# PSUM bank assignment and transpose placement around the last attention step and the entry into the FFN

A Trainium2 kernel in raw Bass, reviewed for correctness before it was run.

## The reference

~~~python
import numpy as np
import jax
import jax.numpy as jnp
def _softmax(x, axis=-1):
    return jax.nn.softmax(x, axis=axis)
def _gelu(x):
    return jax.nn.gelu(x, approximate=True)
def _silu(x):
    return jax.nn.silu(x)
def _sigmoid(x):
    return jax.nn.sigmoid(x)
def _layernorm(x, axis=-1, eps=1e-05):
    m = jnp.mean(x, axis=axis, keepdims=True)
    v = jnp.var(x, axis=axis, keepdims=True)
    return (x - m) / jnp.sqrt(v + eps)
def _scatter_add(tgt, idx, src, axis=0):
    return tgt.at[idx].add(src)
def _segment_sum(src, seg, n):
    return jax.ops.segment_sum(src, seg, n)
kernel_name = 'mk_xattn_ffn_d1_seqx_r8_d23dfc'
def setup_inputs(seed: int=0):
    np.random.seed(seed)
    _w = jnp.asarray
    def _rec_inputs():
        import jax
        import jax.numpy as jnp
        _rk = jax.random.key(seed)
        x = -0.0003929 + 0.9999 * jax.random.normal(jax.random.fold_in(_rk, 1), (32, 64, 512), jnp.float32)
        _lenS = 64 - jax.random.randint(jax.random.fold_in(_rk, 7), (32,), 0, max(1, 64 // 4) + 1, jnp.int32)
        _lenS2 = 64 - jax.random.randint(jax.random.fold_in(_rk, 8), (32,), 0, max(1, 64 // 4) + 1, jnp.int32)
        _ctx_4096P = jax.random.normal(jax.random.fold_in(_rk, 11), (32, 16, 512), jnp.float32)
        _ctx_4096c = jax.random.dirichlet(jax.random.fold_in(_rk, 511), 0.3 * jnp.ones((16,), jnp.float32), (32, 64))
        _ctx_4096t = jnp.einsum('bsk,bkd->bsd', _ctx_4096c, _ctx_4096P)
        _ctx_4096t = _ctx_4096t * jax.lax.rsqrt(jnp.mean(jnp.square(_ctx_4096t)) + 1e-12) * 0.953939
        ctx_4096 = 2.81802e-05 + 1.00001 * (_ctx_4096t + 0.3 * jax.random.normal(jax.random.fold_in(_rk, 611), (32, 64, 512), jnp.float32))
        return (x, ctx_4096)
    x, ctx_4096 = _rec_inputs()
    def _L0_xattn_setup():
        import jax, jax.numpy as jnp
        import numpy as np
        HID = 512
        NHEAD = 32
        NKV = 8
        HDIM = 128
        G = NHEAD // NKV
        key = jax.random.key(seed)
        ks = jax.random.split(key, 6)
        s = 0.02
        B, L = (2, 256)
        return {'query': jax.random.normal(ks[0], (B, L, HID), jnp.float32), 'kv': jax.random.normal(ks[1], (B, L, HID), jnp.float32), 'Wq': jax.random.normal(ks[2], (HID, NHEAD * HDIM), jnp.float32) * s, 'bq': jnp.zeros((NHEAD * HDIM,), jnp.float32), 'Wkv': jax.random.normal(ks[3], (HID, 2 * NKV * HDIM), jnp.float32) * s, 'bkv': jnp.zeros((2 * NKV * HDIM,), jnp.float32), 'Wo': jax.random.normal(ks[4], (NHEAD * HDIM, HID), jnp.float32) * s, 'bo': jnp.zeros((HID,), jnp.float32)}
    _L0_xattn_all = _L0_xattn_setup()
    _L0_xattn_in = {k: v for k, v in _L0_xattn_all.items() if k in ('Wq', 'bq', 'Wkv', 'bkv', 'Wo', 'bo')}
    del _L0_xattn_all
    def _L0_ffn_setup():
        import jax, jax.numpy as jnp
        import numpy as np
        HIDDEN = 512
        SPARSITY_RATIO = 0.1
        BLOCK_SIZE = max(1, int(HIDDEN * SPARSITY_RATIO * 2))
        def _block_diag_mask(h: int, block_size: int) -> jnp.ndarray:
            idx = jnp.arange(h) // block_size
            return idx[:, None] == idx[None, :]
        key = jax.random.key(seed)
        kx, kw = jax.random.split(key)
        x = jax.random.normal(kx, (8, 256, HIDDEN), dtype=jnp.float32)
        mask = _block_diag_mask(HIDDEN, BLOCK_SIZE)
        eye = jnp.eye(HIDDEN, dtype=jnp.float32)
        W = eye + 0.1 * jax.random.normal(kw, (HIDDEN, HIDDEN), dtype=jnp.float32)
        W = W * mask.astype(jnp.float32) + eye * (~mask).astype(jnp.float32)
        return {'x': x, 'W': W, 'mask': mask}
    _L0_ffn_all = _L0_ffn_setup()
    _L0_ffn_in = {k: v for k, v in _L0_ffn_all.items() if k in ('W', 'mask')}
    del _L0_ffn_all
    return {'x': x, 'ctx_4096': ctx_4096, 'L0_xattn_Wq': _L0_xattn_in['Wq'], 'L0_xattn_bq': _L0_xattn_in['bq'], 'L0_xattn_Wkv': _L0_xattn_in['Wkv'], 'L0_xattn_bkv': _L0_xattn_in['bkv'], 'L0_xattn_Wo': _L0_xattn_in['Wo'], 'L0_xattn_bo': _L0_xattn_in['bo'], 'L0_ffn_W': _L0_ffn_in['W'], 'L0_ffn_mask': _L0_ffn_in['mask']}
def reference(x, ctx_4096, L0_xattn_Wq, L0_xattn_bq, L0_xattn_Wkv, L0_xattn_bkv, L0_xattn_Wo, L0_xattn_bo, L0_ffn_W, L0_ffn_mask):
    import jax
    import jax.numpy as jnp
    def _L0_xattn_ref(query, kv, Wq, bq, Wkv, bkv, Wo, bo):
        import jax, jax.numpy as jnp
        import numpy as np
        HID = 512
        NHEAD = 32
        NKV = 8
        HDIM = 128
        G = NHEAD // NKV
        B, L, _ = query.shape
        Lk = kv.shape[1]
        scale = jnp.asarray(1.0 / np.sqrt(HDIM), query.dtype)
        q = (query @ Wq + bq).reshape(B, L, NKV, G, HDIM)
        k_, v_ = jnp.split(kv @ Wkv + bkv, 2, axis=-1)
        k = k_.reshape(B, Lk, NKV, HDIM)
        v = v_.reshape(B, Lk, NKV, HDIM)
        scores = jnp.einsum('blkgd,bmkd->bkglm', q, k) * scale
        attn = jax.nn.softmax(scores, axis=-1)
        o = jnp.einsum('bkglm,bmkd->blkgd', attn, v).reshape(B, L, NHEAD * HDIM)
        return o @ Wo + bo
    def _L0_ffn_ref(x, W, mask):
        import jax, jax.numpy as jnp
        import numpy as np
        HIDDEN = 512
        SPARSITY_RATIO = 0.1
        BLOCK_SIZE = max(1, int(HIDDEN * SPARSITY_RATIO * 2))
        def _block_diag_mask(h: int, block_size: int) -> jnp.ndarray:
            idx = jnp.arange(h) // block_size
            return idx[:, None] == idx[None, :]
        sparse_W = W * mask.astype(W.dtype)
        return jnp.einsum('bsh,oh->bso', x, sparse_W)
    x = x + _L0_xattn_ref(_layernorm(x, axis=-1), ctx_4096, L0_xattn_Wq, L0_xattn_bq, L0_xattn_Wkv, L0_xattn_bkv, L0_xattn_Wo, L0_xattn_bo)
    x = x + _L0_ffn_ref(_layernorm(x, axis=-1), L0_ffn_W, L0_ffn_mask)
    return x
_drawn_inputs = setup_inputs
def setup_inputs(seed=0):
    import zlib
    import numpy as np
    out = dict(_drawn_inputs(seed))
    spreads = {'L0_xattn_bq': (0.0, 0.8), 'L0_xattn_bkv': (0.0, 0.1), 'L0_xattn_bo': (0.0, 0.1)}
    factors = {}
    for name, (base, spread) in spreads.items():
        noise = np.random.default_rng([zlib.crc32(name.encode()), seed]).standard_normal(out[name].shape)
        drawn = base * np.exp(spread * noise) if base else spread * noise
        out[name] = jnp.asarray(drawn.astype(out[name].dtype))
    for name, factor in factors.items():
        out[name] = (out[name] * factor).astype(out[name].dtype)
    return out
~~~

## The kernel before

This version passed the check below.

Parts that the change does not touch are left out, as marked.

~~~python
from contextlib import ExitStack
import concourse.bass as bass
from concourse import mybir
F32 = mybir.dt.float32
F32R = mybir.dt.float32r
U8 = mybir.dt.uint8
ALU = mybir.AluOpType
ACT = mybir.ActivationFunctionType
AX_X = mybir.AxisListType.X
P = 128
EPS = 1e-5
def xattn_ffn(nc, x, ctxT, wq, bqkv, wkv, wo, bo, ffn_wT, ffn_maskT, out):
    TOKENS, D = x.shape
    NKV, HD, NB = bqkv.shape
    GQ = NB - 2
    L = 64
    KT = D // P
    HALVES = 2
    HT = TOKENS // HALVES
    GT = 512
    NG = HT // GT
    NT = GT // P
    HN = HT // P
    STEPS = NKV * NG
    KVW = NKV * HD
    SCALE = float(HD) ** -0.5
    FFN_ORDER = [0, 2, 3, 1]
    STAGED = [0, 1, 2, 3, 4, 7]
    assert HD == P and HALVES == 2 and NG == 2 and NT == 4 and KT == 4 and GQ == 4 and D == GQ * HD
    with ExitStack() as ctx:
        def sb(name, shape, dt=F32):
            return ctx.enter_context(nc.sbuf_tensor(name, shape, dt))
        def sem(name):
            return ctx.enter_context(nc.semaphore(name))
# ... lines 35 to 37 left out
        cT_lo = sb("cT_lo", [P, KT, HT], F32R)
        acc = sb("acc", [P, HN, D])
        wq_hi = sb("wq_hi", [P, KT, GQ * HD], F32R)
        wq_lo = sb("wq_lo", [P, KT, GQ * HD], F32R)
# ... lines 42 to 63 left out
        pT_hi = sb("pT_hi", [P, NT, 2 * P], F32R)
        pT_lo = sb("pT_lo", [P, NT, 2 * P], F32R)
        o_hi = sb("o_hi", [P, NT, GQ, 2, L], F32R)
        o_lo = sb("o_lo", [P, NT, GQ, 2, L], F32R)
        row_max = sb("row_max", [P, 16])
        row_sum = sb("row_sum", [P, 16])
        row_inv = sb("row_inv", [P, 16])
        stats = sb("stats", [P, NT, 6])
        mean, gap, var, root, guess, square, rstd = [
            sb(n, [P, NT]) for n in ("mean", "gap", "var", "root", "guess", "square", "rstd")]
        ps01 = ctx.enter_context(nc.psum_tensor("ps01", [P, 2, 512], F32))
        ps = [ctx.enter_context(nc.psum_tensor(f"ps{b}", [P, 512], F32)) for b in range(2, 6)]
        ps67 = ctx.enter_context(nc.psum_tensor("ps67", [P, 2, 512], F32))
        def bank(b):
            return ps01[:, b, :] if b < 2 else ps67[:, b - 6, :] if b >= 6 else ps[b - 2][:, :]
        B_K, B_Q, B_O, B_VT, B_V = 2, [3, 4, 5, 2], [6, 7, 0, 1], 3, 4
        S_BANKS, B_Y, B_T, B_X = [ps67, ps01], [5, 2, 3, 4], [6, 0], [7, 1, 5, 4]
        B_F = [2, 3, 0, 6]
        qkv_loaded, qkv_hi_done, qkv_ready = sem("qkv_loaded"), sem("qkv_hi_done"), sem("qkv_ready")
        wo_loaded, wo_hi_done, wo_ready = sem("wo_loaded"), sem("wo_hi_done"), sem("wo_ready")
        kv_loaded, bias_set = sem("kv_loaded"), sem("bias_set")
        kv_ready = sem("kv_ready")
        wk0_loaded, wk0_hi_done, wk0_ready, q0_half = sem("wk0_loaded"), sem("wk0_hi_done"), sem("wk0_ready"), sem("q0_half")
        ffn_loaded, ffn_masked = sem("ffn_loaded"), sem("ffn_masked")
        ffn_hi_done, ffn_ready = sem("ffn_hi_done"), sem("ffn_ready")
        x_loaded, acc_loaded, acc_ready = sem("x_loaded"), sem("acc_loaded"), sem("acc_ready")
        ctx_loaded = [sem(f"ctx_loaded{n}") for n in range(2)]
        ctx0_loaded = [sem(f"ctx0_loaded{k}") for k in range(KT)]
        ctx_hi_done, ctx_ready = sem("ctx_hi_done"), sem("ctx_ready")
        bo_loaded, ident_zero, ident_ready = sem("bo_loaded"), sem("ident_zero"), sem("ident_ready")
        spilled, rest_loaded, stored = sem("spilled"), sem("rest_loaded"), sem("stored")
        stats_done, aggr_done, var_done = sem("stats_done"), sem("aggr_done"), sem("var_done")
        root_done, newton, rstd_done = sem("root_done"), sem("newton"), sem("rstd_done")
        xn_done, xT_mm, xT_hi_done, xT_ready = sem("xn_done"), sem("xT_mm"), sem("xT_hi_done"), sem("xT_ready")
        k_mm, k_hi_done, k_ready = sem("k_mm"), sem("k_hi_done"), sem("k_ready")
        q_mm, q_hi_done, q_ready = sem("q_mm"), sem("q_hi_done"), sem("q_ready")
        vT_mm, vT_done = sem("vT_mm"), sem("vT_done")
# ... lines 101 to 105 left out
        pT_mm, pT_hi_done, pT_ready = sem("pT_mm"), sem("pT_hi_done"), sem("pT_ready")
        o_mm, o_hi_done, o_ready = sem("o_mm"), sem("o_hi_done"), sem("o_ready")
        y_mm, y_left = sem("y_mm"), sem("y_left")
        f_mm, f_added = sem("f_mm"), sem("f_added")
        x_groups = x.rearrange("(u n p) d -> u p n d", p=P, n=NT)
        out_groups = out.rearrange("(u n p) d -> u p n d", p=P, n=NT)
        ctx_tiles = ctxT.rearrange("(k p) (u t) -> k u p t", p=P, t=GT)
        wq_heads = wq.rearrange("(k p) (g n) -> g p k n", p=P, n=GQ * HD)
        wk_heads = wkv[:, 0:KVW].rearrange("(k p) (g n) -> g p k n", p=P, n=HD)
        wv_heads = wkv[:, KVW:2 * KVW].rearrange("(k p) (g n) -> g p k n", p=P, n=HD)
        wo_heads = wo.rearrange("(g h p) n -> g p h n", p=P, h=GQ)
        def f32(ap):
            return ap.bitcast(F32)
        def score_term(i, term):
            return S_BANKS[i][:, :, :].rearrange("p i (x two m) -> p (i x) two m", two=2, m=L)[:, :, term, :]
        def acc_group(n):
            return acc[:, n * NT:(n + 1) * NT, :]
        def rest(r):
            u = FFN_ORDER[r - 4]
            return wo_stage[:, :, :] if u < NG else acc_group(u - NG)
        def place(r):
            return r % 2
        def ctx_staged(r, k):
            return wo_stage[:, k, :] if r == 0 else ctx_stage[:, k % 2, :]
        block = ctx.enter_context(nc.Block())
        @block.sync
        def _(sp):
            def load_qkv(g, half):
                sp.wait_ge(qkv_ready, half * NKV + g)
                sp.dma_start(wkv_stage[:, 0, :, :], wk_heads[g]).then_inc(kv_loaded, 16)
                sp.dma_start(wkv_stage[:, 1, :, :], wv_heads[g]).then_inc(kv_loaded, 16)
                sp.dma_start(bias_stage[:, :], bqkv[g]).then_inc(kv_loaded, 16)
                sp.dma_start(wq_stage[:, :, :], wq_heads[g]).then_inc(qkv_loaded, 16)
            def load_first():
                load_x(0)
                sp.dma_start(wkv_stage[:, 0, :, :], wk_heads[0]).then_inc(wk0_loaded, 16)
                for k in range(KT):
                    sp.dma_start(ctx_staged(0, k), ctx_tiles[k, 0]).then_inc(ctx0_loaded[k], 16)
                sp.dma_start(wq_stage[:, :, :], wq_heads[0]).then_inc(qkv_loaded, 16)
                sp.dma_start(bias_stage[:, :], bqkv[0]).then_inc(kv_loaded, 16)
                sp.dma_start(wkv_stage[:, 1, :, :], wv_heads[0]).then_inc(kv_loaded, 16)
            def load_wo(g, half):
                if isinstance(g, int) and half * NKV + g == 0:
                    sp.wait_ge(ctx_ready, KT)
                else:
                    sp.wait_ge(wo_ready, half * NKV + g)
                sp.dma_start(wo_stage[:, :, :], wo_heads[g]).then_inc(wo_loaded, 16)
            def load_x(r):
                if r:
                    sp.wait_ge(xT_mm, r * NT)
                source = x_groups[r] if r < 4 else out_groups[FFN_ORDER[r - 4]]
                sp.dma_start(x_stage[:, :, :], source).then_inc(x_loaded, 16)
            def load_ctx(r, tiles=range(KT)):
# ... lines 159 to 163 left out
            def load_acc(r):
                if r >= NG:
                    sp.wait_ge(y_left, NT + (STEPS - NG + (r - NG) + 1) * NT)
                    sp.dma_start(out_groups[r - NG], acc_group(r - NG)).then_inc(spilled, 16)
                    sp.wait_ge(spilled, 16 * (r - NG + 1))
# ... lines 169 to 269 left out
        def _(act):
# ... lines 271 to 289 left out
            def roots(r):
                act.wait_ge(var_done, r + 1)
                nc.scalar.activation(root[:, :], var[:, :], ACT.Sqrt).then_inc(root_done, 1)
            def xT_hi_parts(r):
                for j in range(NT):
                    act.wait_ge(xT_mm, r * NT + (j + 1))
                    t = place(r) * NT + j
                    copy(xT_hi[:, :, t * P:(t + 1) * P],
                         bank(B_X[j]).rearrange("p (k t) -> p k t", k=KT)).then_inc(xT_hi_done, 1)
            def k_hi_part(S, G, n):
                act.wait_ge(k_mm, S + 1)
                if n == 0:
                    act.wait_ge(bias_set, G + 1)
                copy(k_parts[:, :, 0, :], bank(B_K).rearrange("p (b l) -> p b l", l=L),
                     bias_now[:, GQ:GQ + 1]).then_inc(k_hi_done, 1)
            def q_hi_part(S, h):
                act.wait_ge(q_mm, S * GQ + (h + 1))
                copy(q_hi[:, :, h, :], bank(B_Q[h]).rearrange("p (b l) -> p b l", l=L),
                     bias_now[:, h:h + 1]).then_inc(q_hi_done, 1)
            def vT_part(S):
                act.wait_ge(vT_mm, S + 1)
                copy(vT, bank(B_VT), bias_now[:, GQ + 1:GQ + 2]).then_inc(vT_done, 1)
            def v_hi_part(S):
                act.wait_ge(v_mm, S + 1)
                copy(v_hi[:, :, :], bank(B_V).rearrange("p (t d) -> p t d", d=HD)).then_inc(v_hi_done, 1)
            def score_term_out(S, i):
                act.wait_ge(s_mm, S * 2 + (i + 1))
# ... lines 317 to 323 left out
                exps(S, 0)
                v_hi_part(S)
                score_term_out(S, 1)
                exps(S, 1)
            def pT_hi_part(S, i):
                act.wait_ge(pT_mm, S * 2 + (i + 1))
                copy(pT_hi[:, :, i * P:(i + 1) * P], bank(B_T[i]).rearrange("p (t q) -> p t q", q=P)).then_inc(pT_hi_done, 1)
            def step(S, G, n, more=True, refill=None):
                if more:
                    k_hi_part(S + 1, G + 1, 1 - n)
                    q_hi_part(S + 1, 0)
                    q_hi_part(S + 1, 1)
                if n == 0:
                    wo_hi_part(G)
                for i in range(4):
                    r, b = i // 2, i % 2
                    act.wait_ge(o_mm, S * 4 + (i + 1))
                    copy(o_hi[:, 2 * r:2 * r + 2, :, b, :].rearrange("p t h l -> p (t h) l"),
                         bank(B_O[i]).rearrange("p (x l) -> p x l", l=L)).then_inc(o_hi_done, 1)
                if not more:
                    act.wait_ge(ffn_masked, 1)
                    copy(wq_hi[:, :, :], wq_stage[:, :, :]).then_inc(ffn_hi_done, 1)
                if refill is not None:
                    if refill < 4:
                        ctx_hi_parts(refill, (0, 1))
                    roots(refill)
                if more:
                    q_hi_part(S + 1, 2)
                    q_hi_part(S + 1, 3)
                    values_and_exps(S + 1)
                    if n == 0 and (refill is None or refill < 4):
                        kv_hi_parts(G + 1)
                    if refill is not None and refill < 4:
                        ctx_hi_parts(refill, (2, 3))
                    if n == 0 and (refill is None or refill < 4):
                        wq_hi_part(G + 1)
                    pT_hi_part(S + 1, 0)
                    pT_hi_part(S + 1, 1)
                if refill is not None:
                    xT_hi_parts(refill)
            act.wait_ge(wk0_loaded, 16)
            copy(wkv_hi[:, 0, :, :], wkv_stage[:, 0, :, :]).then_inc(wk0_hi_done, 1)
            ctx_hi_parts(0, (0, 1))
            roots(0)
            ctx_hi_parts(0, (2, 3))
            wq_hi_part(0)
            act.wait_ge(kv_loaded, 32)
            copy(bias_now[:, :], bias_stage[:, :]).then_inc(bias_set, 1)
            copy(wkv_hi[:, 1, :, :], wkv_stage[:, 1, :, :]).then_inc(qkv_hi_done, 1)
            xT_hi_parts(0)
            k_hi_part(0, 0, 0)
            ctx_hi_parts(1, (0, 1))
            q_hi_part(0, 0)
            roots(1)
            q_hi_part(0, 1)
            q_hi_part(0, 2)
            ctx_hi_parts(1, (2, 3))
            q_hi_part(0, 3)
            values_and_exps(0)
            pT_hi_part(0, 0)
            xT_hi_parts(1)
            pT_hi_part(0, 1)
            for half in range(HALVES):
                S0, G0 = half * STEPS, half * NKV
                with act.Fori(0, NKV - 1) as g:
                    step(S0 + g * NG, G0 + g, 0)
                    step(S0 + g * NG + 1, G0 + g, 1)
                step(S0 + (STEPS - 2), G0 + (NKV - 1), 0, refill=2 * half + 2)
                step(S0 + (STEPS - 1), G0 + (NKV - 1), 1, more=(half == 0), refill=2 * half + 3)
            for r in (6, 7):
                roots(r)
                xT_hi_parts(r)
        @block.vector
        def _(dve):
            def low(o, psum, hi, bias=None):
                if bias is None:
                    return nc.vector.tensor_tensor(o, psum, f32(hi), ALU.subtract)
                return nc.vector.scalar_tensor_tensor(out=o, in0=psum, scalar=bias, in1=f32(hi),
                                                      op0=ALU.add, op1=ALU.subtract)
            def norm_input(r):
                return x_stage[:, :, :] if r in STAGED else rest(r)
            def norm_stats(r):
                if r in STAGED:
                    dve.wait_ge(x_loaded, 16 * (STAGED.index(r) + 1))
                else:
                    dve.wait_ge(y_left, NT + (2 * STEPS - 2 + FFN_ORDER[r - 4] - NG + 1) * NT)
                for j in range(NT):
                    last = nc.vector.bn_stats(stats[:, j, :], norm_input(r)[:, j, :])
                last.then_inc(stats_done, 1)
                dve.wait_ge(stats_done, r + 1)
                nc.vector.tensor_tensor(mean[:, :], stats[:, :, 1], stats[:, :, 4], ALU.add)
                nc.vector.tensor_tensor(gap[:, :], stats[:, :, 1], stats[:, :, 4], ALU.subtract)
                nc.vector.tensor_tensor(var[:, :], stats[:, :, 2], stats[:, :, 5], ALU.add).then_inc(aggr_done, 1)
                dve.wait_ge(aggr_done, r * 2 + 1)
                nc.vector.tensor_scalar(mean[:, :], mean[:, :], 0.5, None, ALU.mult)
                nc.vector.tensor_tensor(gap[:, :], gap[:, :], gap[:, :], ALU.mult)
                nc.vector.tensor_scalar(var[:, :], var[:, :], 1.0 / D, EPS, ALU.mult, ALU.add).then_inc(aggr_done, 1)
                dve.wait_ge(aggr_done, r * 2 + 2)
                nc.vector.scalar_tensor_tensor(out=var[:, :], in0=gap[:, :], scalar=0.25, in1=var[:, :],
                                               op0=ALU.mult, op1=ALU.add).then_inc(var_done, 1)
            def normed(r):
                dve.wait_ge(root_done, r + 1)
                nc.vector.reciprocal(guess[:, :], root[:, :]).then_inc(newton, 1)
                dve.wait_ge(newton, r * 4 + 1)
                nc.vector.tensor_tensor(square[:, :], guess[:, :], guess[:, :], ALU.mult).then_inc(newton, 1)
                dve.wait_ge(newton, r * 4 + 2)
                nc.vector.tensor_tensor(square[:, :], square[:, :], var[:, :], ALU.mult).then_inc(newton, 1)
                dve.wait_ge(newton, r * 4 + 3)
                nc.vector.tensor_scalar(square[:, :], square[:, :], -0.5, 1.5, ALU.mult, ALU.add).then_inc(newton, 1)
                dve.wait_ge(newton, r * 4 + 4)
                nc.vector.tensor_tensor(rstd[:, :], guess[:, :], square[:, :], ALU.mult).then_inc(rstd_done, 1)
                dve.wait_ge(rstd_done, r + 1)
                for j in range(NT):
                    nc.vector.tensor_scalar(x_stage[:, j, :], norm_input(r)[:, j, :], mean[:, j:j + 1],
                                            rstd[:, j:j + 1], ALU.subtract, ALU.mult).then_inc(xn_done, 1)
            def xT_lo_parts(r):
                for j in range(NT):
                    dve.wait_ge(xT_hi_done, r * NT + (j + 1))
                    t = place(r) * NT + j
                    low(xT_lo[:, :, t * P:(t + 1) * P], bank(B_X[j]).rearrange("p (k t) -> p k t", k=KT),
                        xT_hi[:, :, t * P:(t + 1) * P]).then_inc(xT_ready, 1)
            def k_lo_part(S):
                dve.wait_ge(k_hi_done, S + 1)
                low(k_parts[:, :, 1, :], bank(B_K).rearrange("p (b l) -> p b l", l=L), k_parts[:, :, 0, :],
                    bias_now[:, GQ:GQ + 1]).then_inc(k_ready, 1)
            def q_lo_part(S, h):
                dve.wait_ge(q_hi_done, S * GQ + (h + 1))
                low(q_lo[:, :, h, :], bank(B_Q[h]).rearrange("p (b l) -> p b l", l=L),
                    q_hi[:, :, h, :], bias_now[:, h:h + 1]).then_inc(q_ready, 1)
            def v_lo_part(S):
                dve.wait_ge(v_hi_done, S + 1)
                low(v_lo[:, :, :], bank(B_V).rearrange("p (t d) -> p t d", d=HD), v_hi[:, :, :]).then_inc(v_ready, 1)
            def shifted_scores(S, i):
                rows = slice(8 * i, 8 * i + 8)
                n = S * 2 + (i + 1)
                dve.wait_ge(term_out, n)
                nc.vector.tensor_tensor(probs[:, i, :, :], score_term(i, 0), probs[:, i, :, :], ALU.add).then_inc(summed, 1)
                dve.wait_ge(summed, n)
                nc.vector.tensor_reduce(row_max[:, rows], probs[:, i, :, :], AX_X, ALU.max).then_inc(max_done, 1)
                dve.wait_ge(max_done, n)
                nc.vector.tensor_tensor(probs[:, i, :, :], probs[:, i, :, :],
                                        row_max[:, rows].unsqueeze(2).broadcast_to([P, 8, L]),
                                        ALU.subtract).then_inc(shifted, 1)
            def divided(S, i):
                rows = slice(8 * i, 8 * i + 8)
                n = S * 2 + (i + 1)
                dve.wait_ge(exp_done, n)
                nc.vector.tensor_reduce(row_sum[:, rows], probs[:, i, :, :], AX_X, ALU.add).then_inc(sum_done, 1)
                dve.wait_ge(sum_done, n)
                nc.vector.reciprocal(row_inv[:, rows], row_sum[:, rows]).then_inc(inv_done, 1)
                dve.wait_ge(inv_done, n)
                nc.vector.tensor_tensor(probs[:, i, :, :], probs[:, i, :, :],
                                        row_inv[:, rows].unsqueeze(2).broadcast_to([P, 8, L]),
                                        ALU.mult).then_inc(probs_ready, 1)
            def pT_lo_part(S, i):
                dve.wait_ge(pT_hi_done, S * 2 + (i + 1))
                low(pT_lo[:, :, i * P:(i + 1) * P], bank(B_T[i]).rearrange("p (t q) -> p t q", q=P),
                    pT_hi[:, :, i * P:(i + 1) * P]).then_inc(pT_ready, 1)
            def step(S, half, n, more=True, refill=None):
                if more:
                    k_lo_part(S + 1)
                    q_lo_part(S + 1, 0)
                    q_lo_part(S + 1, 1)
                for i in range(4):
                    r, b = i // 2, i % 2
                    dve.wait_ge(o_hi_done, S * 4 + (i + 1))
                    low(o_lo[:, 2 * r:2 * r + 2, :, b, :].rearrange("p t h l -> p (t h) l"),
                        bank(B_O[i]).rearrange("p (x l) -> p x l", l=L),
                        o_hi[:, 2 * r:2 * r + 2, :, b, :].rearrange("p t h l -> p (t h) l")).then_inc(o_ready, 1)
                if not more:
                    dve.wait_ge(ffn_loaded, 32)
                    nc.vector.tensor_tensor(wq_stage[:, :, :], wq_stage[:, :, :], mask_stage, ALU.mult).then_inc(ffn_masked, 1)
                if refill is not None:
                    norm_stats(refill)
                if more:
                    q_lo_part(S + 1, 2)
                    q_lo_part(S + 1, 3)
                    shifted_scores(S + 1, 0)
                if refill is not None:
                    normed(refill)
                if more:
                    divided(S + 1, 0)
                    v_lo_part(S + 1)
                    shifted_scores(S + 1, 1)
                    divided(S + 1, 1)
                dve.wait_ge(acc_ready, half * NG + n + 1)
                for j in range(NT):
                    t = n * NT + j
                    if more and j == NT - 1:
                        pT_lo_part(S + 1, 0)
                        pT_lo_part(S + 1, 1)
                    dve.wait_ge(y_mm, S * NT + (j + 1))
                    nc.vector.tensor_tensor(acc[:, t, :], bank(B_Y[j]), acc[:, t, :], ALU.add).then_inc(y_left, 1)
                if refill is not None:
                    xT_lo_parts(refill)
            def ffn_sums(r, tiles=range(NT)):
                if FFN_ORDER[r - 4] < NG:
                    dve.wait_ge(rest_loaded, 16 if r == 4 else 32)
                for j in tiles:
                    dve.wait_ge(f_mm, (r - 4) * NT + (j + 1))
                    nc.vector.tensor_tensor(rest(r)[:, j, :], bank(B_F[j]), rest(r)[:, j, :], ALU.add).then_inc(f_added, 1)
            nc.vector.memset(gap[:, :], 0.0).then_inc(y_left, NT)
            norm_stats(0)
            for k in (0, 1):
                dve.wait_ge(ctx_hi_done, k + 1)
                nc.vector.tensor_tensor(cT_lo[:, k, 0:GT], ctx_staged(0, k), f32(cT_hi[:, k, 0:GT]),
                                        ALU.subtract).then_inc(ctx_ready, 1)
            normed(0)
            dve.wait_ge(qkv_hi_done, 1)
            nc.vector.tensor_tensor(wq_lo[:, 2:KT, :], wq_stage[:, 2:KT, :], f32(wq_hi[:, 2:KT, :]),
                                    ALU.subtract).then_inc(q0_half, 1)
            xT_lo_parts(0)
            k_lo_part(0)
            norm_stats(1)
# ... lines 538 to 547 left out
            divided(0, 1)
            xT_lo_parts(1)
            pT_lo_part(0, 1)
            for half in range(HALVES):
                S0 = half * STEPS
                with dve.Fori(0, NKV - 1) as g:
                    step(S0 + g * NG, half, 0)
                    step(S0 + g * NG + 1, half, 1)
                step(S0 + (STEPS - 2), half, 0, refill=2 * half + 2)
                step(S0 + (STEPS - 1), half, 1, more=(half == 0), refill=2 * half + 3)
            norm_stats(6)
            normed(6)
            ffn_sums(4)
            xT_lo_parts(6)
            ffn_sums(5, (0, 1))
            norm_stats(7)
# ... lines 564 to 570 left out
        def _(pe):
            def product(o, pairs, between=None):
                last = 3 * len(pairs) - 1
                for n, ((a_hi, a_lo), (b_hi, b_lo)) in enumerate(pairs):
                    for i, (a, b) in enumerate(((a_hi, b_hi), (a_hi, b_lo), (a_lo, b_hi))):
                        mm = nc.tensor.matmul(o, a, b, start=(3 * n + i == 0), stop=(3 * n + i == last),
                                              skip_group_check=between is not None)
                        if between is not None and 3 * n + i < last:
                            between(3 * n + i)
                return mm
            def turn_x(r, last_y=None):
                for j in range(NT):
                    if last_y is not None and j >= 2:
                        pe.wait_ge(y_left, last_y + (1 if j == 2 else NT))
                    pe.wait_ge(xn_done, r * NT + (j + 1))
                    for k in range(KT):
                        mm = nc.tensor.transpose(bank(B_X[j])[:, k * P:(k + 1) * P], x_stage[:, j, k * P:(k + 1) * P],
                                                 ident[:, :])
                    mm.then_inc(xT_mm, 1)
            def proj_k(n):
                t = slice(n * GT, (n + 1) * GT)
                product(bank(B_K), [((wkv_hi[:, 0, k, :], wkv_lo[:, 0, k, :]), (cT_hi[:, k, t], cT_lo[:, k, t]))
                                    for k in range(KT)]).then_inc(k_mm, 1)
            def proj_q(n, h, between=None):
                t = slice(n * GT, (n + 1) * GT)
                product(bank(B_Q[h]), [((wq_hi[:, k, h * HD:(h + 1) * HD], wq_lo[:, k, h * HD:(h + 1) * HD]),
                                        (xT_hi[:, k, t], xT_lo[:, k, t])) for k in range(KT)], between).then_inc(q_mm, 1)
            def proj_v(n, between):
                t = slice(n * GT, (n + 1) * GT)
                product(bank(B_VT), [((wkv_hi[:, 1, k, :], wkv_lo[:, 1, k, :]), (cT_hi[:, k, t], cT_lo[:, k, t]))
                                     for k in range(KT)], between).then_inc(vT_mm, 1)
            def turn_v(S):
                pe.wait_ge(vT_done, S + 1)
                for j in range(NT):
                    mm = nc.tensor.transpose(bank(B_V)[:, j * P:(j + 1) * P], vT[:, j * P:(j + 1) * P], ident[:, :])
                mm.then_inc(v_mm, 1)
            def score(i, m):
                b = m // 2
                o = S_BANKS[i][:, b // 4, (b % 4) * 2 * L:(b % 4 + 1) * 2 * L]
                heads = slice(2 * i, 2 * i + 2)
                if m % 2 == 0:
                    nc.tensor.matmul(o, q_hi[:, b, heads, :].rearrange("p h l -> p (h l)"),
                                     k_parts[:, b, :, :].rearrange("p i m -> p (i m)"),
                                     start=True, stop=False, skip_group_check=True)
                else:
                    mm = nc.tensor.matmul(o[:, 0:L], q_lo[:, b, heads, :].rearrange("p h l -> p (h l)"),
                                          k_parts[:, b, 0, :], start=False, stop=True, skip_group_check=True)
                    if m == 15:
                        mm.then_inc(s_mm, 1)
            def turn_probs(S, i):
                pe.wait_ge(probs_ready, S * 2 + (i + 1))
                for c in range(NT):
                    mm = nc.tensor.transpose(bank(B_T[i])[:, c * P:(c + 1) * P],
                                             probs[:, i, 2 * c:2 * c + 2, :].rearrange("p b m -> p (b m)"),
                                             ident[:, :])
                mm.then_inc(pT_mm, 1)
            def attend(r):
                for j in (2 * r, 2 * r + 1):
                    for a, w in ((v_hi, pT_hi), (v_hi, pT_lo), (v_lo, pT_hi)):
                        for b in range(2):
                            o = bank(B_O[2 * r + b])[:, (j % 2) * 256:(j % 2) * 256 + 256]
                            mm = nc.tensor.matmul(o, a[b * L:(b + 1) * L, j, :], w[b * L:(b + 1) * L, j, :],
                                                  start=(a is v_hi and w is pT_hi), stop=(a is v_lo))
                            if j % 2 == 1 and a is v_lo:
                                mm.then_inc(o_mm, 1)
            def project_out(next_step=None, between=None):
                for j in range(NT):
                    if j == NT - 1 and next_step is not None:
                        turn_probs(next_step, 0)
                        turn_probs(next_step, 1)
                        pe.wait_ge(v_ready, next_step + 1)
                    product(bank(B_Y[j]), [((o_hi[:, j, h, :, :].rearrange("p b l -> p (b l)"),
                                             o_lo[:, j, h, :, :].rearrange("p b l -> p (b l)")),
                                            (wo_hi[:, h, :], wo_lo[:, h, :])) for h in range(GQ)],
                            between if j == 0 else None).then_inc(y_mm, 1)
            def under_q(S):
                def between(n):
                    score(0, n)
                return between
            def under_v(S):
                def between(n):
                    if n < 5:
                        score(0, 11 + n)
                    elif n == 5:
                        pe.wait_ge(q_ready, (S + 1) * GQ)
                    else:
                        score(1, n - 6)
                return between
            def under_y(S):
                def between(n):
                    if n == 2:
                        turn_v(S)
                    score(1, 5 + n)
                return between
            def step(S, G, half, n, more=True, refill=None):
                if more:
                    m = 1 - n
                    last = n == 1 and refill is not None
                    filled = 2 * half + 1 if m else 2 * half + 2 if last else 2 * half
                    if m == 0:
                        pe.wait_ge(kv_ready, G + 2)
                    pe.wait_ge(ctx_ready, (filled + 1) * KT)
                    pe.wait_ge(y_left, S * NT + 2)
                    proj_k(m)
                    pe.wait_ge(y_left, S * NT + 4)
                    if m == 0:
                        pe.wait_ge(qkv_ready, G + 2)
                    pe.wait_ge(xT_ready, (filled + 1) * NT)
                    proj_q(m, 0)
                    proj_q(m, 1)
                else:
                    pe.wait_ge(xT_ready, refill * NT)
                pe.wait_ge(pT_ready, S * 2 + 2)
                pe.wait_ge(v_ready, S + 1)
                attend(0)
                attend(1)
                if more:
                    proj_q(m, 2)
                    pe.wait_ge(k_ready, S + 2)
                    pe.wait_ge(q_ready, S * GQ + (GQ + 2))
                    pe.wait_ge(o_ready, S * 4 + 2)
                    proj_q(m, 3, under_q(S + 1))
                    pe.wait_ge(o_ready, S * 4 + 4)
                    proj_v(m, under_v(S + 1))
                else:
                    pe.wait_ge(o_ready, S * 4 + 4)
                if n == 0:
                    pe.wait_ge(wo_ready, G + 1)
                if more:
                    project_out(S + 1, under_y(S + 1))
                else:
                    project_out()
                if refill is not None:
                    turn_x(refill, S * NT + NT)
            def ffn(r, tiles=range(NT)):
                pe.wait_ge(xT_ready, (r + 1) * NT)
                for j in tiles:
                    if r > 4:
                        pe.wait_ge(f_added, (r - 5) * NT + j + 1)
                    t = slice((place(r) * NT + j) * P, (place(r) * NT + j + 1) * P)
                    product(bank(B_F[j]), [((xT_hi[:, k, t], xT_lo[:, k, t]), (wq_hi[:, k, :], wq_lo[:, k, :]))
                                           for k in range(KT)]).then_inc(f_mm, 1)
            pe.wait_ge(ident_ready, 1)
            turn_x(0)
            pe.wait_ge(wk0_ready, 1)
            pe.wait_ge(ctx_ready, KT)
            proj_k(0)
            pe.wait_ge(qkv_ready, 1)
            pe.wait_ge(q0_half, 1)
            pe.wait_ge(xT_ready, NT)
            proj_q(0, 0)
            proj_q(0, 1)
# ... lines 723 to 731 left out
            pe.wait_ge(summed, 2)
            turn_x(1)
            turn_probs(0, 1)
            for half in range(HALVES):
                S0, G0 = half * STEPS, half * NKV
                with pe.Fori(0, NKV - 1) as g:
                    step(S0 + g * NG, G0 + g, half, 0)
                    step(S0 + g * NG + 1, G0 + g, half, 1)
                step(S0 + (STEPS - 2), G0 + (NKV - 1), half, 0, refill=2 * half + 2)
                step(S0 + (STEPS - 1), G0 + (NKV - 1), half, 1, more=(half == 0), refill=2 * half + 3)
            pe.wait_ge(ffn_ready, 1)
            ffn(4)
            turn_x(6)
            ffn(5)
            ffn(6, (0, 1))
            turn_x(7)
            ffn(6, (2, 3))
            ffn(7)
def kernel(x, ctx_4096, L0_xattn_Wq, L0_xattn_bq, L0_xattn_Wkv, L0_xattn_bkv, L0_xattn_Wo, L0_xattn_bo,
# ... lines 751 to 754 left out
    B, S, D = x.shape
    HD = 128
# ... lines 757 to 771 left out
    args = {n: nc.dram_tensor(n, a.shape, mybir.dt.from_np(a.dtype), kind="ExternalInput").ap() for n, a in arrays.items()}
    out = nc.dram_tensor("out", (B * S, D), F32, kind="ExternalOutput").ap()
# ... lines 774 to 777 left out
~~~

## The change

The last attention step no longer stalls at its start for the first FFN input group to be transposed and split. That group's transposes move from the end of step 30 into step 31, between the attention product and the output projection, where the PE would otherwise wait for `o_ready`. To make room, the last step uses its own banks, `B_O_LAST` and `B_Y_LAST` = [6, 0, 2, 3]. These are disjoint from the transpose banks `B_X` = [7, 1, 5, 4], so attention and projection outputs do not collide with transposed inputs.

~~~diff
--- before.py
+++ after.py
@@ -78,8 +78,9 @@
             return ps01[:, b, :] if b < 2 else ps67[:, b - 6, :] if b >= 6 else ps[b - 2][:, :]
         B_K, B_Q, B_O, B_VT, B_V = 2, [3, 4, 5, 2], [6, 7, 0, 1], 3, 4
         S_BANKS, B_Y, B_T, B_X = [ps67, ps01], [5, 2, 3, 4], [6, 0], [7, 1, 5, 4]
         B_F = [2, 3, 0, 6]
+        B_O_LAST, B_Y_LAST = [6, 0, 2, 3], [6, 0, 2, 3]
         qkv_loaded, qkv_hi_done, qkv_ready = sem("qkv_loaded"), sem("qkv_hi_done"), sem("qkv_ready")
         wo_loaded, wo_hi_done, wo_ready = sem("wo_loaded"), sem("wo_hi_done"), sem("wo_ready")
         kv_loaded, bias_set = sem("kv_loaded"), sem("bias_set")
         kv_ready = sem("kv_ready")
@@ -126,8 +127,9 @@
         def place(r):
             return r % 2
         def ctx_staged(r, k):
             return wo_stage[:, k, :] if r == 0 else ctx_stage[:, k % 2, :]
+        LAST_REFILL = 2 * HALVES + 1
         block = ctx.enter_context(nc.Block())
         @block.sync
         def _(sp):
             def load_qkv(g, half):
@@ -338,10 +340,11 @@
                 for i in range(4):
                     r, b = i // 2, i % 2
                     act.wait_ge(o_mm, S * 4 + (i + 1))
                     copy(o_hi[:, 2 * r:2 * r + 2, :, b, :].rearrange("p t h l -> p (t h) l"),
-                         bank(B_O[i]).rearrange("p (x l) -> p x l", l=L)).then_inc(o_hi_done, 1)
+                         bank((B_O if more else B_O_LAST)[i]).rearrange("p (x l) -> p x l", l=L)).then_inc(o_hi_done, 1)
                 if not more:
+                    xT_hi_parts(refill - 1)
                     act.wait_ge(ffn_masked, 1)
                     copy(wq_hi[:, :, :], wq_stage[:, :, :]).then_inc(ffn_hi_done, 1)
                 if refill is not None:
                     if refill < 4:
@@ -358,9 +361,9 @@
                     if n == 0 and (refill is None or refill < 4):
                         wq_hi_part(G + 1)
                     pT_hi_part(S + 1, 0)
                     pT_hi_part(S + 1, 1)
-                if refill is not None:
+                if refill is not None and refill != LAST_REFILL - 1:
                     xT_hi_parts(refill)
             act.wait_ge(wk0_loaded, 16)
             copy(wkv_hi[:, 0, :, :], wkv_stage[:, 0, :, :]).then_inc(wk0_hi_done, 1)
             ctx_hi_parts(0, (0, 1))
@@ -487,11 +490,12 @@
                 for i in range(4):
                     r, b = i // 2, i % 2
                     dve.wait_ge(o_hi_done, S * 4 + (i + 1))
                     low(o_lo[:, 2 * r:2 * r + 2, :, b, :].rearrange("p t h l -> p (t h) l"),
-                        bank(B_O[i]).rearrange("p (x l) -> p x l", l=L),
+                        bank((B_O if more else B_O_LAST)[i]).rearrange("p (x l) -> p x l", l=L),
                         o_hi[:, 2 * r:2 * r + 2, :, b, :].rearrange("p t h l -> p (t h) l")).then_inc(o_ready, 1)
                 if not more:
+                    xT_lo_parts(refill - 1)
                     dve.wait_ge(ffn_loaded, 32)
                     nc.vector.tensor_tensor(wq_stage[:, :, :], wq_stage[:, :, :], mask_stage, ALU.mult).then_inc(ffn_masked, 1)
                 if refill is not None:
                     norm_stats(refill)
@@ -512,10 +516,10 @@
                     if more and j == NT - 1:
                         pT_lo_part(S + 1, 0)
                         pT_lo_part(S + 1, 1)
                     dve.wait_ge(y_mm, S * NT + (j + 1))
-                    nc.vector.tensor_tensor(acc[:, t, :], bank(B_Y[j]), acc[:, t, :], ALU.add).then_inc(y_left, 1)
-                if refill is not None:
+                    nc.vector.tensor_tensor(acc[:, t, :], bank((B_Y if more else B_Y_LAST)[j]), acc[:, t, :], ALU.add).then_inc(y_left, 1)
+                if refill is not None and refill != LAST_REFILL - 1:
                     xT_lo_parts(refill)
             def ffn_sums(r, tiles=range(NT)):
                 if FFN_ORDER[r - 4] < NG:
                     dve.wait_ge(rest_loaded, 16 if r == 4 else 32)
@@ -623,24 +627,24 @@
                     mm = nc.tensor.transpose(bank(B_T[i])[:, c * P:(c + 1) * P],
                                              probs[:, i, 2 * c:2 * c + 2, :].rearrange("p b m -> p (b m)"),
                                              ident[:, :])
                 mm.then_inc(pT_mm, 1)
-            def attend(r):
+            def attend(r, banks=B_O):
                 for j in (2 * r, 2 * r + 1):
                     for a, w in ((v_hi, pT_hi), (v_hi, pT_lo), (v_lo, pT_hi)):
                         for b in range(2):
-                            o = bank(B_O[2 * r + b])[:, (j % 2) * 256:(j % 2) * 256 + 256]
+                            o = bank(banks[2 * r + b])[:, (j % 2) * 256:(j % 2) * 256 + 256]
                             mm = nc.tensor.matmul(o, a[b * L:(b + 1) * L, j, :], w[b * L:(b + 1) * L, j, :],
                                                   start=(a is v_hi and w is pT_hi), stop=(a is v_lo))
                             if j % 2 == 1 and a is v_lo:
                                 mm.then_inc(o_mm, 1)
-            def project_out(next_step=None, between=None):
+            def project_out(next_step=None, between=None, banks=B_Y):
                 for j in range(NT):
                     if j == NT - 1 and next_step is not None:
                         turn_probs(next_step, 0)
                         turn_probs(next_step, 1)
                         pe.wait_ge(v_ready, next_step + 1)
-                    product(bank(B_Y[j]), [((o_hi[:, j, h, :, :].rearrange("p b l -> p (b l)"),
+                    product(bank(banks[j]), [((o_hi[:, j, h, :, :].rearrange("p b l -> p (b l)"),
                                              o_lo[:, j, h, :, :].rearrange("p b l -> p (b l)")),
                                             (wo_hi[:, h, :], wo_lo[:, h, :])) for h in range(GQ)],
                             between if j == 0 else None).then_inc(y_mm, 1)
             def under_q(S):
@@ -677,14 +681,14 @@
                         pe.wait_ge(qkv_ready, G + 2)
                     pe.wait_ge(xT_ready, (filled + 1) * NT)
                     proj_q(m, 0)
                     proj_q(m, 1)
-                else:
-                    pe.wait_ge(xT_ready, refill * NT)
                 pe.wait_ge(pT_ready, S * 2 + 2)
                 pe.wait_ge(v_ready, S + 1)
-                attend(0)
-                attend(1)
+                if not more:
+                    pe.wait_ge(y_left, S * NT + 3)
+                attend(0, B_O if more else B_O_LAST)
+                attend(1, B_O if more else B_O_LAST)
                 if more:
                     proj_q(m, 2)
                     pe.wait_ge(k_ready, S + 2)
                     pe.wait_ge(q_ready, S * GQ + (GQ + 2))
@@ -692,16 +696,19 @@
                     proj_q(m, 3, under_q(S + 1))
                     pe.wait_ge(o_ready, S * 4 + 4)
                     proj_v(m, under_v(S + 1))
                 else:
+                    turn_x(refill - 1, S * NT)
                     pe.wait_ge(o_ready, S * 4 + 4)
                 if n == 0:
                     pe.wait_ge(wo_ready, G + 1)
                 if more:
                     project_out(S + 1, under_y(S + 1))
                 else:
-                    project_out()
-                if refill is not None:
+                    project_out(banks=B_Y_LAST)
+                if not more:
+                    turn_x(refill)
+                elif refill is not None and refill != LAST_REFILL - 1:
                     turn_x(refill, S * NT + NT)
             def ffn(r, tiles=range(NT)):
                 pe.wait_ge(xT_ready, (r + 1) * NT)
                 for j in tiles:
~~~

## The check

The check is the build for the chip, then a run in the instruction-level simulator with its race detector on. The run must end, and the outputs must be finite and agree with the reference within bounds. The ways it can end:

A. it passes
B. a data race: two accesses to the same memory (SBUF, PSUM or DRAM) that nothing orders, a PSUM bank conflict among them
C. a semaphore race: a wait that different increments can meet, or an increment or clear that is not ordered with a wait and can change what the wait sees
D. deadlock or hang: instructions wait on each other for ever, whether the build finds the cycle, the simulator stops, or the run times out
E. NaN or inf turns up in an output or on the way
F. wrong values: finite, but they differ from the reference by more than the check allows
G. a read of memory that was never written or still holds another tile's data, or an access out of bounds
H. the build refuses the kernel: no space, an operand or instruction that the hardware rules do not allow, or a check of the builder such as low-precision accumulation
I. the chip stops the program with an error

## The review, before the run

Real numbers: STEPS = 16, so the steps are S = 0..31. `refill=4` falls on S = 30. `refill=5` with `more=False` falls on S = 31. `LAST_REFILL - 1` is 4, so refills 2 and 3 in the first half keep their old path. `y_left` starts at 4 from the memset, so tile j of step S brings it to 4 + 4S + j + 1.

**Attend in step 31, banks 6, 0, 2, 3.** Banks 6 and 0 last held `B_T`; `pe.wait_ge(pT_ready, S * 2 + 2)` covers both the ACT and DVE reads. Banks 2 and 3 held y tiles 1 and 2 of step 30. The new `pe.wait_ge(y_left, S * NT + 3)` waits for 127 = 4 + 120 + 3. Safe. The two row halves (b = 0, 1) still go to different banks.

**turn_x(4, S * NT).** Banks 7 and 1 last held scores, consumed before `probs_ready`, which `turn_probs(31)` waited for. Bank 5 (y tile 0 of step 30) needs 125, and the wait is 125. Bank 4 (y tile 3) needs 128, and the wait is 128. Safe. Dropping the `xT_ready` wait is fine because attend no longer touches 7 or 1.

**project_out in step 31, banks 6, 0, 2, 3.** `pe.wait_ge(o_ready, S * 4 + 4)` covers all four o banks. ACT and DVE select the same lists by `more`. Safe.

**turn_x(5), no `last_y`.** It overwrites group 4 in banks 7, 1, 5, 4. It waits for `xn_done` 21..24. Those increments come from `normed(5)`, after `xT_lo_parts(4)` in the DVE program, and that waited for `xT_hi_done`. Safe for these banks.

**x_stage.** `normed(5)` overwrites what `turn_x(4)` reads. DVE first passes `xT_hi_done` 20, which follows `xT_mm` 20. Safe.

**xT_hi and xT_lo.** Place 0 is last read by `proj_q` in step 29, and place 1 in step 30. Both precede the new transposes in PE order. Safe.

**Deadlock.**
- PE attend feeds ACT `o_hi`, then DVE `o_lo`.
- PE `turn_x(4)` needs only step-30 DVE work; ACT and DVE then split group 4.
- DVE masks, ACT copies `wq_hi`, `roots(5)` feeds `normed(5)`, and that feeds `turn_x(5)`.
- No cycle. Each `xT_*` count still advances by 4 per group.

**Entry into ffn(4): least trust.** `B_F = [2, 3, 0, 6]` is exactly the set of banks in `B_Y_LAST`. `ffn` waits on `f_added` only `if r > 4`. So `ffn(4)` starts after just `ffn_ready` ≥ 1 and `xT_ready` ≥ 20.

Previously `turn_x(5, S * NT + NT)` ended with a wait for `y_left` ≥ 31·4 + 4 + 4 = 132. That wait also released the projection banks for the FFN. It is gone, because `turn_x(refill)` now passes no `last_y`.

The remaining waits do not replace it. In DVE's step 31 the order is `xT_lo_parts(4)`, mask, `norm_stats(5)`, `normed(5)`, and only then the four adds into `acc`. `xT_ready` = 20 and `xn_done` = 24 therefore both precede the adds. `ffn_ready` descends from `ffn_masked` and `ffn_hi_done`, which also precede them. Its producer is not shown; nothing visible suggests that it waits for `y_left`.

So PE writes bank 2 (FFN tile 0) with no order against DVE reading bank 2 (y tile 2, `y_left` 131). Bank 3 against y tile 3, bank 0 against tile 1 and bank 6 against tile 0 have the same gap.

The window is real in time too. After its wait for `xn_done` 24 the PE has only one tile's four transposes left, while DVE still has up to four 512-wide adds from PSUM. The Trainium skill's PSUM page says that a TensorE write and a VectorE read of one bank and quadrant must be ordered by software. An ordering-based detector reports it even if the timing happens to separate the two. If it escaped, y tiles could be lost and values would be wrong.

Shapes, dtypes, start/stop flags and numerics are otherwise unchanged.

A 0.13, B 0.78, C 0.01, D 0.02, E 0.01, F 0.03, G 0.01, H 0.01, I 0.00

Forecast: B

## The result

The version failed with a data race.

~~~text
PsumBankConflict: PSUM bank conflict (core 0): PE WRITE(ps2) and the earlier DVE READ(ps2) both use PSUM bank 2, partitions 0-31, and nothing orders them: the earlier instruction is DVE instruction #1040 and engine PE is only synchronized with DVE instructions through #1037. Two engines may not access one 2048-byte PSUM bank within the same 32-partition quadrant at the same time, reads included and whether or not their bytes overlap (here partitions 0-127 on DVE and 0-127 on PE): the bank is one single-ported RAM per partition and the hardware does not arbitrate. On trn2 the NEFF runs to completion and NRT reports TRAINIUM_NC_ERROR_TYPE_PSUM_COLLISION (NRT_EXEC_COMPLETED_WITH_ERR, code 1004), a colliding read can return corrupted data and a colliding Activation or DVE write is mostly dropped; measured for every pairing of a PE write, an Activation read or write and a DVE read or write in one block, clean across quadrants and across banks. Order the two with a semaphore wait, or put them on different banks. (neuron-cc's scheduler fences such pairs, in a pass concourse does not run; Tile serializes the accesses to each PSUM bank.)
Prior Instruction I-1713 : DVE TensorTensor wait:S[y_mm]>=127 out=[dt.float32@acc_set+3072:[[4096, 128], [1, 512]]] in=[dt.float32@ps2_set:[[512, 128], [1, 512]], dt.float32@acc_set+3072:[[4096, 128], [1, 512]]] op=AluOpType.add  update:S[y_left]++1
Current Instruction I-3713 :  PE Matmult wait:S[xT_ready]>=20 out=[dt.float32@ps2_set:[[512, 128], [1, 512]]] in=[dt.float32r@wq_hi_set:[[2048, 128], [1, 512]], dt.float32r@xT_hi_set:[[4096, 128], [1, 128]]] start_tensor_calc=True stop_tensor_calc=False tile_size=(128, 128) tile_position=(0, 0) 
~~~

## The repair

A later version passed the same check. Against the failing version:

~~~diff
--- before.py
+++ after.py
@@ -72,20 +72,19 @@
         mean, gap, var, root, guess, square, rstd = [
             sb(n, [P, NT]) for n in ("mean", "gap", "var", "root", "guess", "square", "rstd")]
         ps01 = ctx.enter_context(nc.psum_tensor("ps01", [P, 2, 512], F32))
         ps = [ctx.enter_context(nc.psum_tensor(f"ps{b}", [P, 512], F32)) for b in range(2, 6)]
         ps67 = ctx.enter_context(nc.psum_tensor("ps67", [P, 2, 512], F32))
         def bank(b):
             return ps01[:, b, :] if b < 2 else ps67[:, b - 6, :] if b >= 6 else ps[b - 2][:, :]
         B_K, B_Q, B_O, B_VT, B_V = 2, [3, 4, 5, 2], [6, 7, 0, 1], 3, 4
         S_BANKS, B_Y, B_T, B_X = [ps67, ps01], [5, 2, 3, 4], [6, 0], [7, 1, 5, 4]
-        B_F = [2, 3, 0, 6]
-        B_O_LAST, B_Y_LAST = [6, 0, 2, 3], [6, 0, 2, 3]
+        B_END = [6, 0, 2, 3]
         qkv_loaded, qkv_hi_done, qkv_ready = sem("qkv_loaded"), sem("qkv_hi_done"), sem("qkv_ready")
         wo_loaded, wo_hi_done, wo_ready = sem("wo_loaded"), sem("wo_hi_done"), sem("wo_ready")
         kv_loaded, bias_set = sem("kv_loaded"), sem("bias_set")
         kv_ready = sem("kv_ready")
         wk0_loaded, wk0_hi_done, wk0_ready, q0_half = sem("wk0_loaded"), sem("wk0_hi_done"), sem("wk0_ready"), sem("q0_half")
         ffn_loaded, ffn_masked = sem("ffn_loaded"), sem("ffn_masked")
         ffn_hi_done, ffn_ready = sem("ffn_hi_done"), sem("ffn_ready")
         x_loaded, acc_loaded, acc_ready = sem("x_loaded"), sem("acc_loaded"), sem("acc_ready")
         ctx_loaded = [sem(f"ctx_loaded{n}") for n in range(2)]
@@ -335,19 +334,19 @@
                     k_hi_part(S + 1, G + 1, 1 - n)
                     q_hi_part(S + 1, 0)
                     q_hi_part(S + 1, 1)
                 if n == 0:
                     wo_hi_part(G)
                 for i in range(4):
                     r, b = i // 2, i % 2
                     act.wait_ge(o_mm, S * 4 + (i + 1))
                     copy(o_hi[:, 2 * r:2 * r + 2, :, b, :].rearrange("p t h l -> p (t h) l"),
-                         bank((B_O if more else B_O_LAST)[i]).rearrange("p (x l) -> p x l", l=L)).then_inc(o_hi_done, 1)
+                         bank((B_O if more else B_END)[i]).rearrange("p (x l) -> p x l", l=L)).then_inc(o_hi_done, 1)
                 if not more:
                     xT_hi_parts(refill - 1)
                     act.wait_ge(ffn_masked, 1)
                     copy(wq_hi[:, :, :], wq_stage[:, :, :]).then_inc(ffn_hi_done, 1)
                 if refill is not None:
                     if refill < 4:
                         ctx_hi_parts(refill, (0, 1))
                     roots(refill)
                 if more:
@@ -485,19 +484,19 @@
             def step(S, half, n, more=True, refill=None):
                 if more:
                     k_lo_part(S + 1)
                     q_lo_part(S + 1, 0)
                     q_lo_part(S + 1, 1)
                 for i in range(4):
                     r, b = i // 2, i % 2
                     dve.wait_ge(o_hi_done, S * 4 + (i + 1))
                     low(o_lo[:, 2 * r:2 * r + 2, :, b, :].rearrange("p t h l -> p (t h) l"),
-                        bank((B_O if more else B_O_LAST)[i]).rearrange("p (x l) -> p x l", l=L),
+                        bank((B_O if more else B_END)[i]).rearrange("p (x l) -> p x l", l=L),
                         o_hi[:, 2 * r:2 * r + 2, :, b, :].rearrange("p t h l -> p (t h) l")).then_inc(o_ready, 1)
                 if not more:
                     xT_lo_parts(refill - 1)
                     dve.wait_ge(ffn_loaded, 32)
                     nc.vector.tensor_tensor(wq_stage[:, :, :], wq_stage[:, :, :], mask_stage, ALU.mult).then_inc(ffn_masked, 1)
                 if refill is not None:
                     norm_stats(refill)
                 if more:
                     q_lo_part(S + 1, 2)
@@ -511,27 +510,27 @@
                     shifted_scores(S + 1, 1)
                     divided(S + 1, 1)
                 dve.wait_ge(acc_ready, half * NG + n + 1)
                 for j in range(NT):
                     t = n * NT + j
                     if more and j == NT - 1:
                         pT_lo_part(S + 1, 0)
                         pT_lo_part(S + 1, 1)
                     dve.wait_ge(y_mm, S * NT + (j + 1))
-                    nc.vector.tensor_tensor(acc[:, t, :], bank((B_Y if more else B_Y_LAST)[j]), acc[:, t, :], ALU.add).then_inc(y_left, 1)
+                    nc.vector.tensor_tensor(acc[:, t, :], bank((B_Y if more else B_END)[j]), acc[:, t, :], ALU.add).then_inc(y_left, 1)
                 if refill is not None and refill != LAST_REFILL - 1:
                     xT_lo_parts(refill)
             def ffn_sums(r, tiles=range(NT)):
                 if FFN_ORDER[r - 4] < NG:
                     dve.wait_ge(rest_loaded, 16 if r == 4 else 32)
                 for j in tiles:
                     dve.wait_ge(f_mm, (r - 4) * NT + (j + 1))
-                    nc.vector.tensor_tensor(rest(r)[:, j, :], bank(B_F[j]), rest(r)[:, j, :], ALU.add).then_inc(f_added, 1)
+                    nc.vector.tensor_tensor(rest(r)[:, j, :], bank(B_END[j]), rest(r)[:, j, :], ALU.add).then_inc(f_added, 1)
             nc.vector.memset(gap[:, :], 0.0).then_inc(y_left, NT)
             norm_stats(0)
             for k in (0, 1):
                 dve.wait_ge(ctx_hi_done, k + 1)
                 nc.vector.tensor_tensor(cT_lo[:, k, 0:GT], ctx_staged(0, k), f32(cT_hi[:, k, 0:GT]),
                                         ALU.subtract).then_inc(ctx_ready, 1)
             normed(0)
             dve.wait_ge(qkv_hi_done, 1)
             nc.vector.tensor_tensor(wq_lo[:, 2:KT, :], wq_stage[:, 2:KT, :], f32(wq_hi[:, 2:KT, :]),
@@ -680,48 +679,50 @@
                     if m == 0:
                         pe.wait_ge(qkv_ready, G + 2)
                     pe.wait_ge(xT_ready, (filled + 1) * NT)
                     proj_q(m, 0)
                     proj_q(m, 1)
                 pe.wait_ge(pT_ready, S * 2 + 2)
                 pe.wait_ge(v_ready, S + 1)
                 if not more:
                     pe.wait_ge(y_left, S * NT + 3)
-                attend(0, B_O if more else B_O_LAST)
-                attend(1, B_O if more else B_O_LAST)
+                attend(0, B_O if more else B_END)
+                attend(1, B_O if more else B_END)
                 if more:
                     proj_q(m, 2)
                     pe.wait_ge(k_ready, S + 2)
                     pe.wait_ge(q_ready, S * GQ + (GQ + 2))
                     pe.wait_ge(o_ready, S * 4 + 2)
                     proj_q(m, 3, under_q(S + 1))
                     pe.wait_ge(o_ready, S * 4 + 4)
                     proj_v(m, under_v(S + 1))
                 else:
                     turn_x(refill - 1, S * NT)
                     pe.wait_ge(o_ready, S * 4 + 4)
                 if n == 0:
                     pe.wait_ge(wo_ready, G + 1)
                 if more:
                     project_out(S + 1, under_y(S + 1))
                 else:
-                    project_out(banks=B_Y_LAST)
+                    project_out(banks=B_END)
                 if not more:
                     turn_x(refill)
                 elif refill is not None and refill != LAST_REFILL - 1:
                     turn_x(refill, S * NT + NT)
             def ffn(r, tiles=range(NT)):
                 pe.wait_ge(xT_ready, (r + 1) * NT)
                 for j in tiles:
-                    if r > 4:
+                    if r == 4:
+                        pe.wait_ge(y_left, 2 * STEPS * NT + j + 1)
+                    else:
                         pe.wait_ge(f_added, (r - 5) * NT + j + 1)
                     t = slice((place(r) * NT + j) * P, (place(r) * NT + j + 1) * P)
-                    product(bank(B_F[j]), [((xT_hi[:, k, t], xT_lo[:, k, t]), (wq_hi[:, k, :], wq_lo[:, k, :]))
+                    product(bank(B_END[j]), [((xT_hi[:, k, t], xT_lo[:, k, t]), (wq_hi[:, k, :], wq_lo[:, k, :]))
                                            for k in range(KT)]).then_inc(f_mm, 1)
             pe.wait_ge(ident_ready, 1)
             turn_x(0)
             pe.wait_ge(wk0_ready, 1)
             pe.wait_ge(ctx_ready, KT)
             proj_k(0)
             pe.wait_ge(qkv_ready, 1)
             pe.wait_ge(q0_half, 1)
             pe.wait_ge(xT_ready, NT)
~~~

## Why

**The two instructions.** The message names a DVE read of bank 2 followed by a PE write of bank 2 with nothing ordering them.

The DVE instruction waits for `y_mm` ≥ 127. In `dve.wait_ge(y_mm, S * NT + (j + 1))`, 127 = 31·4 + 3, so this is step 31, tile j = 2. Its output `acc_set+3072` agrees: t = 4 + 2 = 6, and 6·512 = 3072. It reads `B_Y_LAST[2]`, which is bank 2.

The PE instruction waits for `xT_ready` ≥ 20, multiplies `xT_hi` from offset 0 by `wq_hi`, and starts an accumulation group. That is the first matmul of `ffn(4)`, tile 0, since (4 + 1)·4 = 20. Its output is `B_F[0]`, also bank 2.

**What was lost.** In the passing version the PE ended step 31 with `turn_x(refill, S * NT + NT)`, so `last_y` was 128. Its j = 3 trip waited for `y_left` ≥ 132. The memset gives 4, and tile j of step 31 brings the count to 129 + j, so 132 means all four adds were done. That wait protected bank 4, which `B_X[3]` and `B_Y[3]` shared. It also released banks 2 and 3 to `ffn(4)`, which has no bank wait of its own because `f_added` is tested only `if r > 4`.

The change gave step 31's projections banks 6, 0, 2, 3, so the transposes no longer overlap them, and it called `turn_x(refill)` with no `last_y`. The wait for 132 disappeared. In the same edit the projection banks became exactly the set in `B_F = [2, 3, 0, 6]`.

**Why the other waits do not help.** In its step 31, DVE runs `xT_lo_parts(4)`, the mask, `norm_stats(5)` and `normed(5)` before the four adds. `xT_ready` = 20 and `xn_done` = 24 are therefore both reached before any add. The message says PE is synchronized with DVE through #1037, while the read is #1040. If the adds are numbered consecutively, they are #1038 to #1041, and #1037 is the last `normed(5)` write, which raises `xn_done` to 24. This numbering is inferred. The message also shows that `ffn_ready`, whose producer is left out above, does not cover the read.

**The repair.** The cure is `pe.wait_ge(y_left, 2 * STEPS * NT + j + 1)` for r = 4, together with `bank(B_END[j])` in `ffn` and `ffn_sums`. The wait is 128 + j + 1 = 129 + j, the count reached when y tile j has been added.

The new bank order is what makes that count right. With `B_END`, FFN tile j takes the bank that y tile j leaves. With the old `B_F`, tile 0 would take bank 2 from y tile 2 and would need 131, so the same wait at 129 would still race (not run). Keeping `B_F` and waiting for 132 before `ffn(4)` would also order these four banks (not run).

This is a real cure. The semaphore is incremented by the very DVE instruction that reads the bank. It closes no cycle: those adds wait on `y_mm` counts that the PE has already produced in program order and on an `acc_ready` count that DVE already passed in step 17, and the DVE work before them is done once `turn_x(5)` has its `xn_done` of 24.

Replacing `B_O_LAST` and `B_Y_LAST` by `B_END` elsewhere is only renaming, since the values are the same.

**Not settled.** The tool reported only bank 2. By reading, banks 3, 0 and 6 had the same gap, but no run shows it. How far the two accesses overlap in time is not shown either.

## On a chip

Yes, it could do harm: the Trainium skill's page "PSUM — Partial Sum Buffer" says a TensorE write and a VectorE read of one bank and quadrant at the same time raise a collision error (status 1004), and the colliding read mostly returns wrong data. A first FFN matmul that lands before the add would also overwrite the projection tile, which follows from the code. Whether the two meet on a given run depends on timing that nothing here measures.

## The review in hindsight

The forecast was right, in both letter and place. The deciding step was to follow the removed wait past its own function: "That wait also released the projection banks for the FFN. It is gone, because `turn_x(refill)` now passes no `last_y`." The review compared `B_F` with `B_Y_LAST` as sets. It then put the remaining waits into DVE program order and showed that `xT_ready` = 20 and `xn_done` = 24 both come before the adds. The tool names the first pair it listed: FFN tile 0 in bank 2 against y tile 2.

It stated that `ffn_ready` descends from `ffn_masked` and `ffn_hi_done`, which the printed code does not show. It also said that the producer is not shown and that nothing visible suggests a wait for `y_left`, and the message agrees that `ffn_ready` does not cover the read. The other closures, such as 127 for `attend` and 125 and 128 for `turn_x(4)`, agree with the code. Apart from that unshown descent, no flaw is visible.

## What to carry to other kernels

When a change removes a wait because its own buffers no longer overlap, list every later access on that engine that relied on the wait without naming it. Check especially the first trip of the next phase, where a guard such as `if r > 4` leaves the opening trip without a wait on its banks. When banks are reassigned, compare the new set with the banks of the phase that follows. A staggered per-tile wait covers a reused bank only if its count includes the earlier tile that leaves that bank, so check the order of the lists as well as their members.
